# A change to a kernel

A Trainium2 kernel in raw Bass. Each change is traced through the code before it is run; then its result is given, and at the end why.

## The inputs

From the reference program:

~~~python
kernel_name = 'mk_xattn_ffn_d1_seqx_r4_2b3bef'
~~~

The reference program's inputs, by name, type and shape:

~~~text
x: float32 [8, 512, 512]
ctx_2048: float32 [8, 1601, 512]
L0_xattn_wq: float32 [512, 512]
L0_xattn_bq: float32 [512]
L0_xattn_wkv: float32 [1024, 512]
L0_xattn_bkv: float32 [1024]
L0_xattn_wp: float32 [512, 512]
L0_xattn_bp: float32 [512]
L0_ffn_w_gate: float32 [512, 8]
L0_ffn_wi_0: float32 [8, 512, 256]
L0_ffn_wi_1: float32 [8, 512, 256]
L0_ffn_wo: float32 [8, 256, 512]
~~~

## The kernel

This version passes the check below. Parts that the changes do not touch are left out, as marked.

~~~python
import itertools
from contextlib import ExitStack, contextmanager
import concourse.bass as bass
from concourse import mybir
F32 = mybir.dt.float32
F16 = mybir.dt.float16
BF16 = mybir.dt.bfloat16
I32 = mybir.dt.int32
U32 = mybir.dt.uint32
ALU = mybir.AluOpType
ACT = mybir.ActivationFunctionType
AX = mybir.AxisListType
P = 128
B, N, C = 8, 512, 512
M = 1601
H, DH = 16, 32
E, TOPK, FF = 8, 2, 256
CC = C // P
QT = N // P
HB = P // DH
NBLK = H // HB
# ... lines 22 to 32 left out
        def sem(name):
            sems.append(held.enter_context(nc.semaphore(name)))
            return sems[-1]
# ... lines 36 to 42 left out
        self.eng, self.sem, self.n = eng, sem, 0
# ... lines 44 to 80 left out
TERMS = 3
GROUP = 2
GROUPS = -(-KT // GROUP)
SLOTS = HB * GROUPS
UNITS = B * NBLK
LAST = UNITS * SLOTS
LAG = 3
NP = 4
KEY_CUTS = [0, 512, 896, 1280, M]
RANGE_TILES = [range(KEY_CUTS[r] // P, -(-KEY_CUTS[r + 1] // P)) for r in range(4)]
STACK_CUTS = [0, KEY_CUTS[3], M]
LATE_GROUP = KEY_CUTS[3] // (GROUP * P)
JOB_ORDER = [("k", 0), ("k", 1), ("v", 0), ("k", 2), ("v", 1), ("k", 3), ("v", 2), ("v", 3)]
FIRST_ORDER = [("k", 0), ("k", 1), ("k", 2), ("v", 0), ("v", 1), ("k", 3), ("v", 2), ("v", 3)]
FIRST_JOBS = [28, 31, 34, 37, 39, 43, 45, 47]
FIRST_QUERIES = [29, 36, 38, 40]
FIRST_CONTEXT = [10, 16, 26, 40]
NRAW = 4
BANKS = 3
SUM_LOW, SUM_HIGH = 0.5, float(2 ** 20)
OUT_HIGH = 1e30
TT = B * N // P
TILES = (B * N * TOPK + E * (P - 1)) // P
assert B * N * TOPK % P == 0
def group_tiles(g):
    return range(GROUP * g, min(GROUP * g + GROUP, KT))
def rows_of(kt):
    return P if kt < KT - 1 else TAIL
def steps_of(job):
    kind, _, r = job
    width = KEY_CUTS[r + 1] - KEY_CUTS[r] if kind == "k" else P
    return [width] * (TERMS * CC * (1 if kind == "k" else len(RANGE_TILES[r])))
OUT_SLOTS = dict(load=-6, bias=-2, round=0, ints=3, turn=6, stats=22)
OUT_SLOTS_END = dict(load=0, bias=4, round=0, ints=1, turn=2, stats=8)
NORM_SLOTS = dict(centre=0, high=1, low=2, xn_turn=7, xn_store=6)
NORM_SLOTS_END = dict(centre=0, high=1, low=2, xn_turn=3, xn_store=3)
QUANT_SLOTS = dict(q_round=0, q_ints=3, q_turn=6)
QUANT_SLOTS_FIRST = dict(q_round=0, q_ints=1, q_turn=2)
FOLLOWS = {
    "gate": dict(logits=1), "project": dict(y=1, x2=2, x2_store=8), "turn": dict(turned=1, project=4),
    "xn_turn": dict(xn_copy=1, gate=4), "q_turn": dict(q_turned=1), "q_project": dict(q_u=1, q_high=4, q_low=5, q_store=8),
    "wp_turn": dict(wp_copy=1), "wp_row": dict(wp_spread=1),
}
FOLLOWS_END = {
    "gate": dict(logits=1), "project": dict(y=1, x2=2, x2_store=3), "turn": dict(turned=1, project=2),
    "xn_turn": dict(xn_copy=1, gate=2), "q_turn": dict(q_turned=1), "q_project": dict(q_u=1, q_high=2, q_low=3, q_store=5),
    "wp_turn": dict(wp_copy=1), "wp_row": dict(wp_spread=1),
}
FIRST, END = -64, LAST + 48
class Plan:
    def __init__(self):
        self.table = {}
        for b in range(B):
            main = b > 0
            at = NBLK * (b - 1) * SLOTS if main else FIRST
# ... lines 136 to 149 stand in the diff
                self.put("q_project", b, kb, at + (82 + 6 * kb if main else FIRST_QUERIES[kb]))
            at = NBLK * (b + 1) * SLOTS
            main = b + 1 < B
            self.put("scales", b, 0, at + (26 if main else 10))
            self.put("aggregate", b, 0, at + (88 if main else 29))
            self.put("norm", b, 0, at + (88 if main else 29))
            for m in range(QT):
                self.put("amax", b, m, at + (18 + 2 * m if main else 6 + m))
                for name, d in (OUT_SLOTS if main else OUT_SLOTS_END).items():
                    self.put(name, b, m, at + d + (28 + 12 * m if main else 11 + 3 * m))
                for name, d in (NORM_SLOTS if main else NORM_SLOTS_END).items():
# ... lines 161 to 167 stand in the diff
        self.end = {}
        for u in range(UNITS):
            new = [(kind, u, r) for kind, r in (JOB_ORDER if u else FIRST_ORDER)]
            if u == 0:
                for job in new:
                    at = FIRST + FIRST_JOBS[new.index(job)]
                    slices.setdefault(at, []).extend((job, m) for m in range(len(steps_of(job))))
                    self.end[job] = at
                continue
            at = (u - 1) * SLOTS
            load = [len(group_tiles(s % GROUPS)) for s in range(SLOTS)]
            total = sum(sum(steps_of(job)) for job in new)
            slot_end = [sum(load[:s + 1]) * total / sum(load) for s in range(SLOTS)]
            spent = 0
            for job in new:
                for m, step in enumerate(steps_of(job)):
                    spent += step
                    s = at + min(sum(e < spent - 0.5 for e in slot_end), SLOTS - 1)
                    slices.setdefault(s, []).append((job, m))
                self.end[job] = s
        for job, s in self.end.items():
            self.put(job[0] + "_ends", job[1], job[2], s + 1)
            if job[0] == "k" and job[2] >= 2:
                self.put("stack", job[1], job[2] - 2, s + 3)
        for v in range(UNITS):
            self.put("normalise", v, 0, (v + 1) * SLOTS + (16 if v % NBLK == 2 else 5))
            self.put("queries", v, 0, (v - 1) * SLOTS + 16 if v else FIRST + 35)
        for name, x in (("small", 5), ("wq_scale", 11), ("wq_ints", 19), ("wq_turn", 20), ("wq_copy", 27), ("sx_turn", 21),
                        ("sx_copy", 26), ("kv_high_k", 17), ("kv_low_k", 25), ("kv_high_v", 30), ("kv_low_v", 33),
                        ("wp_scale", 48), ("wp_ints", 50), ("wp_row", 50)):
            self.put(name, 0, 0, FIRST + x)
        for half in range(2):
            self.put("wp_turn", 0, half, FIRST + 52 + half)
        self.work, self.bank, self.turn, self.finish = {}, {}, {}, {}
        free_from, count = [FIRST] * BANKS, [0] * BANKS
        waiting, alone_until = [], FIRST
        def start(job, until):
            n = min(range(BANKS), key=lambda n: free_from[n])
            self.bank[job], self.turn[job] = n, count[n]
            count[n] += 1
            free_from[n] = until
        for s in range(FIRST, END):
            inside = 0 <= s < LAST
            for job, m in slices.get(s, []):
                if m == 0:
                    assert min(free_from) <= s, (job, s)
                    start(job, self.end[job] + (3 if inside else 2))
                self.work.setdefault(s, []).append((job, m))
                if m == len(steps_of(job)) - 1:
                    self.finish[job] = len(self.finish) + 1
            for kind in FOLLOWS:
                waiting += [(kind, b, m) for b, m in self.at(kind, s)]
            while waiting and min(free_from) <= s and (not inside or alone_until <= s):
                job = waiting.pop(0)
                start(job, s + (4 if inside else 2))
                alone_until = s + 4
                self.finish[job] = len(self.finish) + 1
                self.work.setdefault(s, []).append((job, None))
                for name, d in (FOLLOWS if inside else FOLLOWS_END)[job[0]].items():
                    self.put(name, job[1], job[2], s + d)
        assert not waiting
    def put(self, name, b, m, s):
        assert FIRST <= s < END, (name, b, m, s)
        self.table.setdefault((name, s), []).append((b, m))
    def at(self, name, s):
        return self.table.get((name, s), [])
def attention_pass(nc, k, t):
    plan = Plan()
    with phase(nc) as (block, sem):
        scores, shifted, lows, used = (sem("a_" + x) for x in ("scores", "exp", "lows", "used"))
        projected, highs = sem("a_projected"), sem("a_highs")
        free = [sem(f"a_free{n}") for n in range(BANKS)]
        keys_in = [[sem(f"a_keys_in{h}{n}") for n in range(2)] for h in range(2)]
        queries_in = [sem(f"a_queries_in{n}") for n in range(2)]
        ctx_in = [sem(f"a_ctx_in{n}") for n in range(NRAW)]
        ctx_high, ctx_split = sem("a_ctx_high"), sem("a_ctx_split")
        out_copied, inverted, out_step, out_ready, dve_step = (
            sem("a_" + x) for x in ("out_copied", "inverted", "out_step", "out_ready", "dve_step"))
        x_in = [sem(f"a_x_in{n}") for n in range(2)]
        measured, q_measured, padded = sem("a_measured"), sem("a_q_measured"), sem("a_padded")
        rounded, o_ints, biased, x2_ready, rooted, centred, xn_high, xn_low = (
            sem("a_" + x) for x in ("rounded", "o_ints", "biased", "x2_ready", "rooted", "centred", "xn_high", "xn_low"))
        x2_out = [sem(f"a_x2_out{m}") for m in range(QT)]
        xn_out = [sem(f"a_xn_out{n}") for n in range(2)]
        q_in, q_rooted, q_centred, q_scaled, q_rounded, q_ints, q_high, q_low, sx_out, sx_in = (
            sem("a_" + x) for x in ("q_in", "q_rooted", "q_centred", "q_scaled", "q_rounded", "q_ints", "q_high",
                                    "q_low", "sx_out", "sx_in"))
        q_out = [sem(f"a_q_out{n}") for n in range(2)]
        scaled = sem("a_scaled")
        first_split = sem("a_first_split")
        first_in, first_keys = [sem(f"a_first_in{n}") for n in range(CC)], sem("a_first_keys")
        biases_in, rows_in, biases, gate_high, kv_in, kv_high, kv_low = (
            sem("a_" + x) for x in ("biases_in", "rows_in", "biases", "gate_high", "kv_in", "kv_high", "kv_low"))
        wq_in, wq_rounded, wq_ints, wq_turned, wq_copied, wp_in, wp_rounded, wp_ints, sx_cut, sx_turned, sx_made = (
            sem("a_" + x) for x in ("wq_in", "wq_rounded", "wq_ints", "wq_turned", "wq_copied", "wp_in", "wp_rounded",
                                    "wp_ints", "sx_cut", "sx_turned", "sx_made"))
        kv_raw = t["p"]
        wq_raw, wp_raw = t["o_full"]
        sx_diag, wp_diag = (t["x_in"][n][:, :].rearrange("p (t n) -> p t n", t=QT) for n in range(2))
        w_q = [[t["p_low"][2 * n + half][:, :].bitcast(BF16).rearrange("p (t c) -> p t c", t=2) for half in range(2)]
               for n in range(2)]
        wq_ps = t["ps_s"][0][:, :].bitcast(BF16).rearrange("p (c o) -> p c o", c=CC)
        def high_of(kind, u, r):
            return 8 * u + (JOB_ORDER if u else FIRST_ORDER).index((kind, r)) + 1
        def wait_matmuls(eng, job):
            eng.wait_ge(projected, plan.finish[job])
        def wait_freed(eng, job):
            eng.wait_ge(free[plan.bank[job]], plan.turn[job] + 1)
        def freed(job):
            return free[plan.bank[job]]
        def bank(job):
            return t["ps_p"][plan.bank[job]]
        def token_rows(a, b, m):
            return a[(b * QT + m) * P:(b * QT + m + 1) * P, :]
        def wait_split(eng, count):
            if count <= CC:
                eng.wait_ge(first_split, count)
            else:
                eng.wait_ge(ctx_split, count - CC)
        def load_context(eng, b, n, landed):
            p = b * 4 * CC + n
            r, c = n // CC, n % CC
            a, e = KEY_CUTS[r], KEY_CUTS[r + 1]
            if p >= NRAW:
                wait_split(eng, p - NRAW + 1)
            eng.dma_start(t["ctx_raw"][p % NRAW][:, 0:e - a],
                          t["ctx_t"][b, c * P:(c + 1) * P, a:e]).then_inc(landed[p % NRAW], 16)
        def stack_keys(eng, u, h, heads, landed):
            wait_freed(eng, ("k", u, 2 + h))
            a, e = STACK_CUTS[h], STACK_CUTS[h + 1]
            for j in heads:
                for s in range(TERMS):
                    eng.dma_start(t["k_stack"][u % 2][s * DH:(s + 1) * DH, j, a:e],
                                  t["k_parts"][j * DH:(j + 1) * DH, s % 2, a:e]).then_inc(landed, 16)
        def wait_keys(eng, u, h):
            by_pool = TERMS * HB // 2 if u % 2 == 0 and h == 0 else 0
            eng.wait_ge(keys_in[h][u % 2], 16 * (TERMS * HB * (u // 2 + 1) - by_pool))
            if u == 0 and h == 0:
                eng.wait_ge(first_keys, 16 * by_pool)
        def context_low(eng, b, n):
            r, c = n // CC, n % CC
            a, e = KEY_CUTS[r], KEY_CUTS[r + 1]
            p = b * 4 * CC + n
            eng.wait_ge(ctx_high, p + 1)
            eng.tensor_tensor(t["ctx"][:, 1, c, a:e], t["ctx_raw"][p % NRAW][:, 0:e - a], t["ctx"][:, 0, c, a:e],
                              ALU.subtract).then_inc(ctx_split if p >= CC else first_split, 1)
        @block.sync
        def _(sp):
            def load_queries(v):
                sp.wait_ge(q_out[v % 2], 32 * (v // 2 + 1))
                if v >= 2:
                    sp.wait_ge(scores, SLOTS * (v - 1))
                b, kb = v // NBLK, v % NBLK
                for s in range(TERMS):
                    sp.dma_start(t["q_stack"][v % 2][s * DH:(s + 1) * DH, :, :],
                                 t["q_t"][1 if s == 2 else 0, kb, :, b * N:(b + 1) * N]
                                 .rearrange("(j d) n -> d j n", d=DH)).then_inc(queries_in[v % 2], 16)
            for s in range(FIRST, END):
                for b, _ in plan.at("q_load", s):
                    if b >= 1:
                        for n in range(2):
                            sp.wait_ge(q_out[n], 32 * (NBLK // 2) * b)
                    sp.dma_start(t["xm"][:, :, :],
                                 t["x"][b * N:(b + 1) * N, :].rearrange("(t p) c -> p t c", p=P)).then_inc(q_in, 16)
                    if b == 0:
                        sp.dma_start(wq_raw[:, :, :], t["wq"].rearrange("(t p) c -> p t c", p=P)).then_inc(wq_in, 16)
                        for part in range(2):
                            for c in range(CC):
                                sp.dma_start(kv_raw[c][:, part * C:(part + 1) * C],
                                             t["wkv_t"][c * P:(c + 1) * P, part * C:(part + 1) * C]).then_inc(kv_in, 16)
                for u, h in plan.at("stack", s):
                    stack_keys(sp, u, h, range(HB) if u or h else range(HB // 2), keys_in[h][u % 2])
# ... lines 340 to 347 stand in the diff
                    sp.wait_ge(q_scaled, 2 * b + 1)
                    with nc.allow_non_contiguous_dma(reason="one scale for each token"):
                        sp.dma_start(t["sx"][b * N:(b + 1) * N].rearrange("(t p) -> p t", p=P),
                                     t["q_scale"][:, :]).then_inc(sx_out, 16)
                for b, _ in plan.at("sx_load", s):
                    sp.wait_ge(sx_out, 16 * b)
                    wait_freed(sp, ("q_project", b - 1, NBLK - 1))
                    sp.dma_start(t["sx_row"][:, :],
                                 t["sx"][b * N:(b + 1) * N][None, :].to_broadcast([P, N])).then_inc(sx_in, 16)
                for b, kb in plan.at("q_store", s):
                    i = b * NBLK + kb
                    sp.wait_ge(q_low, i + 1)
                    sp.dma_start(t["q_t"][:, kb, :, b * N:(b + 1) * N].rearrange("s p n -> p s n"),
                                 t["q_parts"][i % 2][:, :, :]).then_inc(q_out[i % 2], 16)
                    sp.dma_start(t["q_full"][kb, :, b * N:(b + 1) * N], t["xm"][:, kb, :]).then_inc(q_out[i % 2], 16)
                for b, m in plan.at("load", s):
                    i = b * QT + m
                    if i >= 2:
                        sp.wait_ge(x2_ready, i - 1)
                    else:
                        wait_freed(sp, ("wp_row", 0, 0))
                    sp.dma_start(t["x_in"][i % 2][:, :], token_rows(t["x"], b, m)).then_inc(x_in[i % 2], 16)
                for b, m in plan.at("x2_store", s):
                    sp.wait_ge(x2_ready, b * QT + m + 1)
                    sp.dma_start(token_rows(t["x2"], b, m), t["o_full"][b % 2][:, m, :]).then_inc(x2_out[m], 16)
                for b, m in plan.at("xn_store", s):
                    i = b * QT + m
                    sp.wait_ge(xn_low, i + 1)
                    sp.dma_start(token_rows(t["xn"], b, m),
                                 t["xn_parts"][i % 2][:, :, :].rearrange("p s c -> p (s c)").bitcast(F32)).then_inc(xn_out[i % 2], 16)
            for n in range(2):
                sp.wait_ge(xn_out[n], 16 * B * QT // 2)
        @block.tensor
        def _(pe):
            def do_scores(s):
                v, j, g = s // SLOTS, s % SLOTS // GROUPS, s % GROUPS
                if s >= 2:
                    pe.wait_ge(shifted, s - 1)
                if s % SLOTS == 0:
                    wait_keys(pe, v, 0)
                    pe.wait_ge(queries_in[v % 2], 16 * TERMS * (v // 2 + 1))
                if s % SLOTS == LATE_GROUP:
                    wait_keys(pe, v, 1)
                for n, kt in enumerate(group_tiles(g)):
                    r = rows_of(kt)
                    mm = pe.matmul(t["ps_s"][s % 2][0:r, n * N:(n + 1) * N],
                                   t["k_stack"][v % 2][0:TERMS * DH, j, kt * P:kt * P + r],
                                   t["q_stack"][v % 2][0:TERMS * DH, j, :], start=True, stop=True)
                mm.then_inc(scores, 1)
            def begin(job):
                if plan.turn[job] >= 1:
                    pe.wait_ge(freed(job), plan.turn[job])
            def project_keys(job, m):
                _, u, r = job
                c, term = m // TERMS, m % TERMS
                w_part, x_part = (0, 0, 1)[term], (0, 1, 0)[term]
                c0, a, e = u % NBLK * P, KEY_CUTS[r], KEY_CUTS[r + 1]
                if m == 0:
# ... lines 406 to 408 left out
                    wait_split(pe, CC * (4 * (u // NBLK) + r + 1))
# ... lines 410 to 413 left out
            def project_values(job, m):
# ... lines 415 to 417 left out
                c0 = C + u % NBLK * P
# ... lines 419 to 446 left out
            def turn_normed(job):
# ... lines 448 to 452 left out
                for part in range(2):
                    for c in range(CC):
                        at = (part * CC + c) * P
                        mm = pe.transpose(ps[:, at:at + P], t["xn_parts"][i % 2][:, part, c * P:(c + 1) * P],
                                          k["id16"][:, :])
                mm.then_inc(projected, 1)
            def project_gate(job):
# ... lines 460 to 462 left out
                for part in range(2):
                    for c in range(CC):
                        mm = pe.matmul(bank(job)[:, 0:2 * E], t["xn_t"][(b * QT + m) % 2][:, part, c, :], t["gate"][:, c, :],
                                       start=(part == 0 and c == 0), stop=(part == 1 and c == CC - 1))
# ... lines 467 to 485 left out
            def do_values(s):
                v, j, g = s // SLOTS, s % SLOTS // GROUPS, s % GROUPS
# ... lines 488 to 492 left out
                for n, kt in enumerate(group_tiles(g)):
# ... lines 494 to 497 left out
                    for low, part in enumerate((p_high, t["p_low"][s % NP])):
                        for q in range(QT):
                            mm = pe.matmul(t["ps_o"][:, q * VC:(q + 1) * VC],
                                           part[0:r, n * N + q * P:n * N + (q + 1) * P], val,
# ... lines 502 to 522 left out
            for s in range(FIRST, END):
# ... lines 524 to 555 left out
                    elif job[0] == "wp_row":
                        spread_wp(job)
                    else:
                        project_queries(job)
                if LAG <= s < LAST + LAG:
                    do_values(s - LAG)
        @block.scalar
        def _(act):
            def exponentials(s):
                g = s % GROUPS
                tiles = group_tiles(g)
                r = rows_of(tiles[-1])
                act.wait_ge(scores, s + 1)
                if s == 0:
                    act.wait_ge(kv_low, 2 * CC)
                if s >= NP:
                    act.wait_ge(used, s - NP + 1)
                act.activation(t["p"][s % NP][0:r, 0:len(tiles) * N], t["ps_s"][s % 2][0:r, 0:len(tiles) * N],
                               ACT.Exp, scale=float(DH) ** -0.5 / WSCALE).then_inc(shifted, 1)
            def keys_high(u, r):
                a, e = KEY_CUTS[r], KEY_CUTS[r + 1]
                wait_matmuls(act, ("k", u, r))
                if u == 0 and r == 0:
                    act.wait_ge(biases, 1)
                if u >= 1 and r == 0:
                    wait_keys(act, u - 1, 0)
                if u >= 1 and r == 3:
                    wait_keys(act, u - 1, 1)
                act.activation(t["k_parts"][:, 0, a:e], bank(("k", u, r))[:, 0:e - a], ACT.Identity,
                               bias=t["bk"][:, u % NBLK:u % NBLK + 1]).then_inc(highs, 1)
            def values_high(u, r):
                tiles = RANGE_TILES[r]
                wait_matmuls(act, ("v", u, r))
                if u >= 2 and r == 0:
                    act.wait_ge(used, SLOTS * (u - 1))
                act.copy(t["v"][u % 2][:, tiles[0]:tiles[-1] + 1, :, :].rearrange("p t h c -> p (t h) c")[:, :, 0:DH],
                         bank(("v", u, r))[:, 0:len(tiles) * P].rearrange("p (t d) -> p t d", d=DH)).then_inc(highs, 1)
            def copy_out(head):
                v, j = head // HB, head % HB
                act.wait_ge(used, GROUPS * (head + 1))
                if j == 0 and v >= 2:
                    act.wait_ge(out_ready, v - 1)
                act.copy(t["o_sums"][v % 2][:, j, :, :],
                         t["ps_o"][:, 0:QT * VC].rearrange("p (q c) -> p q c", q=QT)).then_inc(out_copied, 1)
            def context_high(b, n):
                p = b * 4 * CC + n
                r, c = n // CC, n % CC
                a, e = KEY_CUTS[r], KEY_CUTS[r + 1]
                if p < CC:
                    act.wait_ge(first_in[p], 16)
                else:
                    act.wait_ge(ctx_in[p % NRAW], 16 * (p // NRAW))
                if b >= 1 and c == 0:
                    wait_matmuls(act, ("v", NBLK * b - 1, r))
                act.copy(t["ctx"][:, 0, c, a:e], t["ctx_raw"][p % NRAW][:, 0:e - a]).then_inc(ctx_high, 1)
            def split_high(part):
                for c in range(CC):
                    act.wait_ge(kv_in, 16 * (part * CC + c + 1))
                    act.mul(t["wkv"][:, 0, c, part * C:(part + 1) * C], kv_raw[c][:, part * C:(part + 1) * C],
                            WSCALE).then_inc(kv_high, 1)
            def weight_ints(n, raw, rounded, ints):
                act.wait_ge(rounded, 1)
                for half in range(2):
                    act.activation(w_q[n][half][:, :, :], raw[:, 2 * half:2 * half + 2, :], ACT.Identity,
                                   bias=t["unround"][:, 0:1]).then_inc(ints, 1)
            with nc.allow_non_contiguous_dma(reason="one bias for each partition"):
                act.dma_start(t["bk"][:, :], t["bkv"][0:C].rearrange("(k p) -> p k", p=P)).then_inc(biases_in, 16)
                act.dma_start(t["bq"][:, :], t["bq_in"].rearrange("(k p) -> p k", p=P)).then_inc(biases_in, 16)
            act.dma_start(t["gate_raw"][:, :, :], t["w_gate"].rearrange("(c p) e -> p c e", p=P)).then_inc(rows_in, 16)
            act.dma_start(t["bv_row"][:, :], t["bkv"][C:2 * C][None, :].to_broadcast([P, C])).then_inc(rows_in, 16)
            act.dma_start(t["bp_row"][:, :], t["bp"][None, :].to_broadcast([P, C])).then_inc(rows_in, 16)
            for s in range(FIRST, END):
                for _ in plan.at("kv_high_k", s):
                    split_high(0)
                for _ in plan.at("kv_high_v", s):
                    split_high(1)
                for _ in plan.at("wq_ints", s):
                    weight_ints(0, wq_raw, wq_rounded, wq_ints)
                for _ in plan.at("wp_ints", s):
                    weight_ints(1, wp_raw, wp_rounded, wp_ints)
                if s > LAG and (s - LAG) % GROUPS == 0 and s <= LAST + LAG:
                    copy_out((s - LAG) // GROUPS - 1)
                if 0 <= s < LAST:
                    exponentials(s)
                for u, r in plan.at("k_ends", s):
                    keys_high(u, r)
                for u, r in plan.at("v_ends", s):
                    values_high(u, r)
                for b, n in plan.at("context", s):
                    context_high(b, n)
                for b, m in plan.at("q_centre", s):
                    act.wait_ge(q_rooted, b + 1)
                    act.activation(t["xm"][:, m, :], t["xm"][:, m, :], ACT.Identity,
                                   bias=t["q_nmean"][:, m:m + 1]).then_inc(q_centred, 1)
                for b, m in plan.at("q_round", s):
                    act.wait_ge(q_scaled, 2 * b + 2)
                    act.activation(t["xm"][:, m, :], t["xm"][:, m, :], ACT.Identity, bias=t["toround"][:, 0:1],
                                   scale=t["q_mul"][:, m:m + 1]).then_inc(q_rounded, 1)
                for b, m in plan.at("q_ints", s):
                    i = b * QT + m
                    act.wait_ge(q_rounded, i + 1)
                    if i >= 1:
                        wait_matmuls(act, ("q_turn", (i - 1) // QT, (i - 1) % QT))
                    act.activation(t["xq"][:, :], t["xm"][:, m, :], ACT.Identity,
                                   bias=t["unround"][:, 0:1]).then_inc(q_ints, 1)
                for b, m in plan.at("q_turned", s):
                    job = ("q_turn", b, m)
                    wait_matmuls(act, job)
                    if b >= 1 and m == 0:
                        wait_matmuls(act, ("q_project", b - 1, NBLK - 1))
                    act.copy(t["xq_t"][:, :, m * P:(m + 1) * P],
                             bank(job)[:, :].bitcast(BF16)[:, 0:C].rearrange("p (c n) -> p c n", c=CC)).then_inc(freed(job), 1)
                for b, kb in plan.at("q_high", s):
                    i = b * NBLK + kb
                    wait_freed(act, ("q_project", b, kb))
# ... lines 671 to 715 left out
        def _(dve):
# ... lines 717 to 725 left out
            def keys_low(u, r):
# ... lines 727 to 729 left out
                dve.scalar_tensor_tensor(out=t["k_parts"][:, 1, a:e], in0=bank(job)[:, 0:e - a],
                                         scalar=t["bk"][:, u % NBLK:u % NBLK + 1], in1=t["k_parts"][:, 0, a:e],
# ... lines 732 to 769 left out
            def split_low(part):
                for c in range(CC):
                    a, e = part * C, (part + 1) * C
                    dve.wait_ge(kv_high, part * CC + c + 1)
# ... lines 774 to 777 left out
            for s in range(FIRST, END):
# ... lines 779 to 818 left out
                if s > LAG + 2 and (s - LAG - 2) % SLOTS == 0 and s <= LAST + LAG + 2:
                    invert((s - LAG - 2) // SLOTS - 1)
# ... lines 821 to 835 left out
                for b, m in plan.at("q_amax", s):
                    dve.wait_ge(q_centred, b * QT + m + 1)
                    done(dve.tensor_reduce(t["q_amax"][:, m:m + 1], t["xm"][:, m, :], AX.X, ALU.max,
                                           apply_absolute_value=True))
                for b, _ in plan.at("q_scales", s):
# ... lines 841 to 844 left out
                    done(dve.tensor_tensor(t["tmp"][:, :], t["q_amax"][:, :], t["q_rstd"][:, :], ALU.mult))
# ... lines 846 to 865 left out
                for b, kb in plan.at("q_low", s):
                    i = b * NBLK + kb
# ... lines 868 to 871 left out
                for b, m in plan.at("amax", s):
                    dve.wait_ge(out_ready, NBLK * (b + 1))
# ... lines 874 to 883 left out
                    wait_matmuls(dve, job)
                    dve.scalar_tensor_tensor(out=t["o_full"][b % 2][:, m, :], in0=bank(job)[:, :],
                                             scalar=t["so"][:, m:m + 1], in1=t["sp_row"][:, :], op0=ALU.mult,
                                             op1=ALU.mult).then_inc(freed(job), 1)
                for b, m in plan.at("stats", s):
                    dve.wait_ge(x2_ready, b * QT + m + 1)
                    done(dve.bn_stats(t["st"][:, QT + m, :], t["o_full"][b % 2][:, m, :]))
                for b, _ in plan.at("aggregate", s):
                    mv = t["moments"][:, b * QT:(b + 1) * QT, :]
                    for m in range(QT):
                        last = dve.bn_aggr(mv[:, m, :], t["st"][:, QT + m, :])
                    done(last)
                    if b >= 1:
                        dve.wait_ge(xn_high, b * QT)
                    guess_inverse(mv[:, :, 1], t["var"][:, :], t["rstd"][:, :]).then_inc(measured, 1)
                for b, m in plan.at("low", s):
                    i = b * QT + m
                    dve.wait_ge(rooted, b + 1)
                    dve.wait_ge(xn_high, i + 1)
                    dve.scalar_tensor_tensor(out=t["xn_parts"][i % 2][:, 1, :], in0=t["o_full"][b % 2][:, m, :],
                                             scalar=t["rstd"][:, m:m + 1], in1=t["xn_parts"][i % 2][:, 0, :],
                                             op0=ALU.mult, op1=ALU.subtract).then_inc(xn_low, 1)
                for b, m in plan.at("logits", s):
                    job = ("gate", b, m)
                    wait_matmuls(dve, job)
                    dve.tensor_reduce(t["logits"][:, b * QT + m, :],
                                      bank(job)[:, 0:2 * E].rearrange("p (two e) -> p e two", two=2), AX.X,
                                      ALU.add).then_inc(freed(job), 1)
        @block.gpsimd
        def _(pool):
            out_done = Steps(pool, out_step)
            def normalise(v):
                b, kb = v // NBLK, v % NBLK
                sums, out = t["o_sums"][v % 2], t["o_full"][b % 2][:, :, kb * P:(kb + 1) * P]
                heads = out.rearrange("p q (j d) -> p j q d", d=DH)
                pool.wait_ge(out_copied, HB * (v + 1))
                if kb == 0 and b >= 2:
                    pool.wait_ge(xn_low, QT * (b - 1))
                out_done(pool.tensor_tensor(heads, sums[:, :, :, 0:DH], sums[:, :, :, DH:2 * DH], ALU.add))
                pool.wait_ge(inverted, v + 1)
                out_done(pool.tensor_tensor(heads, heads, t["o_inv"][:, v, :, :, None].to_broadcast([P, HB, QT, DH]),
                                            ALU.mult))
                pool.tensor_tensor(out, out, t["bv_row"][:, None, kb * P:(kb + 1) * P].to_broadcast([P, QT, P]),
                                   ALU.add).then_inc(out_ready, 1)
            def inverse_std(v, rstd):
                r = t["rstd_tmp"][:, :]
                for n in range(3):
                    out_done(pool.tensor_tensor(r, rstd, rstd, ALU.mult))
                    out_done(pool.tensor_tensor(r, r, v, ALU.mult))
                    out_done(pool.tensor_scalar(r, r, -0.5, 1.5, ALU.mult, ALU.add))
                    last = pool.tensor_tensor(rstd, rstd, r, ALU.mult)
                    if n < 2:
                        out_done(last)
                return last
            for s in range(FIRST, END):
# ... lines 939 to 952 stand in the diff
                        pool.wait_ge(q_centred, b * QT)
                        pool.wait_ge(q_scaled, 2 * b)
                    out_done(pool.tensor_scalar(t["q_nmean"][:, :], t["q_mv"][:, :, 0], -1.0, None, ALU.mult))
                    inverse_std(t["q_var"][:, :], t["q_rstd"][:, :]).then_inc(q_rooted, 1)
                for b, _ in plan.at("norm", s):
                    mv = t["moments"][:, b * QT:(b + 1) * QT, :]
                    pool.wait_ge(measured, b + 1)
                    if b >= 1:
                        pool.wait_ge(xn_low, b * QT)
                    out_done(pool.tensor_scalar(t["nmean"][:, :], mv[:, :, 0], -1.0, None, ALU.mult))
                    inverse_std(t["var"][:, :], t["rstd"][:, :]).then_inc(rooted, 1)
                for v, _ in plan.at("normalise", s):
                    normalise(v)
                for b, m in plan.at("bias", s):
                    i = b * QT + m
                    pool.wait_ge(x_in[i % 2], 16 * (i // 2 + 1))
                    pool.tensor_tensor(t["x_in"][i % 2][:, :], t["x_in"][i % 2][:, :], t["bp_row"][:, :],
                                       ALU.add).then_inc(biased, 1)
                for b, m in plan.at("x2", s):
                    i = b * QT + m
                    wait_freed(pool, ("project", b, m))
                    pool.wait_ge(biased, i + 1)
                    pool.tensor_tensor(t["o_full"][b % 2][:, m, :], t["o_full"][b % 2][:, m, :], t["x_in"][i % 2][:, :],
                                       ALU.add).then_inc(x2_ready, 1)
def attention(nc, k, t):
    with ExitStack() as held:
        sb = lambda name, shape, dt=F32: sbuf(nc, held, "a_" + name, shape, dt)
        t = dict(t)
        t["ctx"] = sb("ctx", [P, 2, CC, KT * P], F16)
        t["ctx_raw"] = [sb(f"ctx_raw{n}", [P, 512]) for n in range(NRAW)]
        t["v"] = [sb(f"v{n}", [P, KT, HB, VC], F16) for n in range(2)]
        t["k_stack"] = [sb(f"k_stack{n}", [TERMS * DH, HB, M], F16) for n in range(2)]
        t["k_parts"] = sb("k_parts", [P, 2, M], F16)
        t["p"] = [sb(f"p{n}", [P, GROUP * N]) for n in range(NP)]
        t["p_low"] = [sb(f"p_low{n}", [P, GROUP * N], F16) for n in range(NP)]
        t["q_stack"] = [sb(f"q_stack{n}", [TERMS * DH, HB, N], F16) for n in range(2)]
        t["o_sums"] = [sb(f"o_sums{n}", [P, HB, QT, VC]) for n in range(2)]
        t["o_full"] = [sb(f"o_full{n}", [P, QT, C]) for n in range(2)]
        t["oq"], t["oq_t"] = sb("oq", [P, C], BF16), sb("oq_t", [P, CC, P], BF16)
        t["x_in"] = [sb(f"x_in{n}", [P, C]) for n in range(2)]
        t["xn_parts"] = [sb(f"xn_parts{n}", [P, 2, C], F16) for n in range(2)]
        t["xn_t"] = [sb(f"xn_t{n}", [P, 2, CC, P], F16) for n in range(2)]
        t["xm"], t["xq"], t["xq_t"] = sb("xm", [P, QT, C]), sb("xq", [P, C], BF16), sb("xq_t", [P, CC, N], BF16)
        t["q_parts"] = [sb(f"q_parts{n}", [P, 2, N], F16) for n in range(2)]
        t["sx_row"], t["unround"] = sb("sx_row", [P, N]), sb("unround", [P, 1])
        t["toround"] = sb("toround", [P, 1])
        t["gate_raw"] = sb("gate_raw", [P, CC, E])
        t["w_amax"], t["w_scale"], t["w_inv"] = (sb(n, [P, 2, CC]) for n in ("w_amax", "w_scale", "w_inv"))
        t["st"], t["q_mv"] = sb("st", [P, 2 * QT, 6]), sb("q_mv", [P, QT, 2])
        for name in ("q_nmean", "q_rstd", "q_amax", "q_scale", "q_mul", "tmp", "o_amax", "so", "o_mul", "nmean", "rstd",
                     "var", "q_var", "rstd_tmp"):
            t[name] = sb(name, [P, QT])
        t["ps_s"] = [held.enter_context(nc.psum_tensor(f"ps_s{n}", [P, GROUP * N], F32)) for n in range(2)]
        t["ps_o"] = banks(nc, held, ["ps_o"])[0]
        t["ps_p"] = banks(nc, held, [f"ps_p{n}" for n in range(BANKS)])
# ... lines 1008 to 1035 left out
def attention_with_maximum(nc, k, t):
    ROUNDS = [range(0, 8), range(8, KT)]
    with ExitStack() as held:
# ... lines 1039 to 1054 left out
        with nc.Fori(0, B) as b, nc.Fori(0, NBLK) as kb, phase(nc) as (block, sem):
# ... lines 1056 to 1063 left out
            def _(sp):
                sp.dma_start(ctx[:, :, :], t["ctx_t"][bass.ds(b, 1), :, :].rearrange("a (c p) n -> p (a c) n", p=P)).then_inc(loaded, 16)
                for n in range(2):
                    sp.dma_start(w[:, n, :, :], t["wkv_t"][:, bass.ds(kb * P + n * C, P)].rearrange("(c p) f -> p c f", p=P)).then_inc(loaded, 16)
# ... lines 1068 to 1165 left out
def project_outputs(nc, k, t):
    with ExitStack() as held:
# ... lines 1168 to 1182 left out
        with nc.Fori(0, B // ROUNDS) as i, phase(nc) as (block, sem):
# ... lines 1184 to 1311 left out
            def _(pe):
# ... lines 1313 to 1332 left out
                for n in range(ROUNDS):
# ... lines 1334 to 1351 left out
                    for m in range(QT):
                        for part in range(2):
                            for c in range(CC):
                                last = pe.matmul(ps_g[:, m * 2 * E:(m + 1) * 2 * E],
                                                 parts_t[:, part, c, m * P:(m + 1) * P], t["gate"][:, c, :],
                                                 start=(part == 0 and c == 0), stop=(part == 1 and c == CC - 1))
# ... lines 1358 to 1362 left out
def route(nc, k, t):
    with ExitStack() as held, phase(nc) as (block, sem):
# ... lines 1365 to 1367 left out
        def weight_piece(e, n, part):
            return t["wi"][:, e, part, 2 * n:2 * n + 2, :] if n < 2 else t["wo"][:, e, part, :, :]
# ... lines 1370 to 1405 left out
        before = sb("before", [P, P])
# ... lines 1407 to 1605 left out
def run_experts(nc, k, t):
    with ExitStack() as held, phase(nc) as (block, sem):
# ... lines 1608 to 1613 left out
        it = [sb(f"it{n}", [P, 2, MB, P], F16) for n in range(2)]
# ... lines 1615 to 1630 left out
        def _(pool):
# ... lines 1632 to 1647 left out
            def scatter(n):
                pool.wait_ge(added, n + 1)
                pool.indirect_dma_start(
                    out=t["out"][:, :], out_offset=bass.IndirectOffsetOnAxis(ap=t["targets"][:, n:n + 1], axis=0),
                    in_=z[n % NZ][:, :], in_offset=None,
                    bounds_check=B * N - 1, oob_is_err=False).then_inc(z_out[n % NZ], 16)
# ... lines 1654 to 1670 left out
        def _(pe):
# ... lines 1672 to 1691 left out
            def turn_inner(n):
# ... lines 1693 to 1695 left out
                for part in range(2):
                    for m in range(MB):
                        at = (part * MB + m) * P
                        last = pe.transpose(ps_i[n % 2][:, at:at + P], parts[n % 2][:, part, m * P:(m + 1) * P],
# ... lines 1700 to 1787 left out
def program(nc, x, ctx_t, wq, bq, wkv_t, bkv, wp, bp, w_gate, wi_0, wi_1, w_out, out):
    x = x.rearrange("b n c -> (b n) c")
    out = out.rearrange("b n c -> (b n) c")
    t = {"x": x, "out": out, "ctx_t": ctx_t, "wkv_t": wkv_t, "bkv": bkv, "bq_in": bq, "wi_0": wi_0, "wi_1": wi_1,
         "w_out": w_out, "wq": wq, "wp": wp, "bp": bp, "w_gate": w_gate}
    for name, shape, dt in (
        ("q_full", (NBLK, P, B * N), F32),
        ("q_t", (2, NBLK, P, B * N), F16),
        ("sx", (B * N,), F32),
        ("o", (B * N, C), F32),
        ("xr", (B * N, 2 * C), F32),
# ... lines 1799 to 1802 left out
    with ExitStack() as held:
# ... lines 1804 to 1810 left out
        with ExitStack() as outputs:
# ... lines 1812 to 1815 left out
            with ExitStack() as early:
                t["wkv"] = sbuf(nc, early, "wkv", [P, 2, CC, 2 * C], F16)
                t["wq_t"] = sbuf(nc, early, "wq_t", [P, CC, C], BF16)
                t["bk"], t["bv_row"] = sbuf(nc, early, "bk", [P, NBLK], F32), sbuf(nc, early, "bv_row", [P, C], F32)
                t["sq"], t["bq"] = (sbuf(nc, early, n, [P, NBLK], F32) for n in ("sq", "bq"))
# ... lines 1821 to 1832 left out
def kernel(**inputs):
# ... lines 1834 to 1847 left out
    args.append(nc.dram_tensor("out_0_dram", (B, N, C), F32, kind="ExternalOutput").ap())
# ... lines 1849 to 1851 left out
~~~

## The check

Each version is built for the chip and then run in the instruction-level simulator with its race detector on. The run must end, and the outputs must be finite and agree with the reference within bounds. A version can fail by a data race, a semaphore race, a deadlock, NaN or inf, wrong values, a read of memory that it has not written, or a refusal by the build. The simulator fills memory that was never written with NaN and refuses most reads of bytes that still belong to an earlier tile. The race detector takes semaphore waits and drains, with what follows from them, as order. Queue order serves between TensorE's matmuls and transposes, except in the row-tile case below; on another engine it does not order a compute instruction's write after an earlier compute instruction's read, whatever the distance. It also counts as data races, when nothing orders them, two engines on one PSUM bank and 32-partition quadrant, reads included; two matmuls from different row tiles of one tiling mode into one bank and quadrant; and two Pool instructions in which different Q7 cores both read or both write the same 16 partitions, the cores being counted from each operand's start partition. A wait on an engine's compute instruction covers its earlier compute instructions. Most reads of SBUF or PSUM bytes last written under another tensor's name are refused, padding included.

## Change 1, to the kernel above

~~~diff
--- before.py
+++ after.py
@@ -136,14 +136,14 @@
             self.put("q_load", b, 0, at)
             self.put("q_aggregate", b, 0, at + (14 if main else 9))
             self.put("q_norm", b, 0, at + (15 if main else 9))
-            self.put("q_scales", b, 0, at + (34 if main else 20))
+            self.put("q_scales", b, 0, at + (31 if main else 20))
             if main:
                 self.put("sx_store", b, 0, at + 36)
                 self.put("sx_load", b, 0, at + 58)
             for m in range(QT):
                 self.put("q_stats", b, m, at + (6 + 2 * m if main else 6))
-                self.put("q_centre", b, m, at + (24 + 2 * m if main else 13))
-                self.put("q_amax", b, m, at + (27 + 2 * m if main else 18))
+                self.put("q_centre", b, m, at + (21 + 2 * m if main else 13))
+                self.put("q_amax", b, m, at + (24 + 2 * m if main else 18))
                 for name, d in (QUANT_SLOTS if main else QUANT_SLOTS_FIRST).items():
                     self.put(name, b, m, at + d + (36 + 12 * m if main else 21 + m))
             for kb in range(NBLK):
@@ -161,7 +161,7 @@
                     self.put(name, b, m, at + d + (100 + 8 * m if main else 30 + 3 * m))
             for r in range(4):
                 for c in range(CC):
-                    at = (NBLK * b - 2) * SLOTS + (12, 19, 25, 31)[r] + (0, 2, 3, 5)[c] if b else FIRST + FIRST_CONTEXT[r]
+                    at = (NBLK * b - 2) * SLOTS + 13 + 7 * r + (0, 2, 3, 5)[c] if b else FIRST + FIRST_CONTEXT[r]
                     self.put("context", b, CC * r + c, at)
                     self.put("context_load", b, CC * r + c, at - 6 if b else FIRST + (0, 4, 12, 42)[r])
         slices = {}
@@ -340,8 +340,6 @@
                 for v, _ in plan.at("queries", s):
                     load_queries(v)
                 for b, n in plan.at("context_load", s):
-                    if b or n >= CC:
-                        load_context(sp, b, n, ctx_in)
                     if b == 0 and n == 2 * CC - 1:
                         sp.dma_start(wp_raw[:, :, :], t["wp"].rearrange("(t p) c -> p t c", p=P)).then_inc(wp_in, 16)
                 for b, _ in plan.at("sx_store", s):
@@ -939,14 +937,17 @@
                 if s == 0:
                     pool.wait_ge(rows_in, 48)
                 for b, n in plan.at("context_load", s):
-                    if b == 0 and n < CC:
-                        load_context(pool, b, n, first_in)
+                    if b == 0 and n < 2 * CC:
+                        load_context(pool, b, n, first_in if n < CC else ctx_in)
                 for u, h in plan.at("stack", s):
                     if u == 0 and h == 0:
                         stack_keys(pool, u, h, range(HB // 2, HB), first_keys)
                 for b, n in plan.at("context", s):
                     if b >= 1 or n >= CC:
                         context_low(pool, b, n)
+                        ahead = b * 4 * CC + n + NRAW
+                        if ahead < B * 4 * CC:
+                            load_context(pool, ahead // (4 * CC), ahead % (4 * CC), ctx_in)
                 for b, _ in plan.at("q_norm", s):
                     pool.wait_ge(q_measured, b + 1)
                     if b >= 1:
~~~

### Trace

1. The diff, hunk by hunk.
 - Hunk 1: for `main` batches, `q_scales` goes from slot +34 to +31, `q_centre` from 24+2m to 21+2m, `q_amax` from 27+2m to 24+2m. Touches `xm`, `q_amax`, `q_scale`, `q_mul`, `tmp`, and semaphores `q_centred`, `q_scaled`.
 - Hunk 2: for b ≥ 1, context range bases (12, 19, 25, 31) become 13, 20, 27, 34. Touches `ctx`, `ctx_raw`, `ctx_high`, `ctx_split`.
 - Hunk 3: SP issues no context loads; its `wp_raw` load stays.
 - Hunk 4: Pool issues loads p = 0..7 at `context_load`, and load p+4 after each of its own `context_low(p)`.

2. Is every context piece loaded exactly once? B·4·CC = 128 pieces. Pool preloads p = 0..3 on `first_in` and p = 4..7 on `ctx_in`. Pool runs `context_low` for p = 4..127, giving `ahead` = 8..131, cut by `if ahead < B * 4 * CC` to 8..127. There is no gap and no duplicate. At p = 12, `ahead` = 16, so b = 1, n = 0. At p = 123, `ahead` = 127. At p = 124 there is no load.

3. Semaphore values. ACT waits `ctx_in[p % NRAW], 16 * (p // NRAW)`. For p = 4 that is 16 on `ctx_in[0]`, met by load 4. For p = 8 it is 32, met by loads 4 and 8. For p = 127 it is 496 = 31 loads on `ctx_in[3]` (7, 11, ..., 127). Could load p+4 fill the count of load p? It waits for split p, and `context_low(p)` waits `ctx_high, p + 1`, which ACT reaches only past its wait for load p. One load per semaphore is in flight, which is what the Trainium skill's DMA page asks for.

4. Is `ctx_raw[p % 4]` free when overwritten? For `ahead` = 8, `wait_split(eng, 5)` becomes `ctx_split` ≥ 1, incremented by `context_low(4)`. That Pool read is therefore complete, not merely issued, and it follows ACT's read through `ctx_high` ≥ 5. For p = 4..7 the wait is `first_split` ≥ 1..4, raised by `context_low` of p = 0..3. Pool skips those (`if b >= 1 or n >= CC`), so their caller stands in left-out lines. Both readers are covered.

5. Can Pool's new wait at FIRST+4 close a cycle? Pool now stands there until `first_split` = 4, whose work belongs to slot FIRST+10. The Pool work held back begins with `q_norm` at FIRST+9, which raises `q_rooted`. The printed ACT consumer is `q_centre` at FIRST+13, after ACT's context at FIRST+10. Loads 0..3 were issued at FIRST+0, before the wait. DVE before FIRST+10 has `small` (5), `q_stats` (6) and `q_aggregate` (9); their bodies are left out, but Pool produces nothing in those slots for them. `q_scales` at FIRST+20 is later. `q_norm` needs `q_measured` from DVE slot 9, before the split. No cycle appears.

6. The rest of the opening. At FIRST+16 Pool does lows 4..7 and loads 8..11. At FIRST+26 it does lows 8..11 and loads 12..15. At FIRST+40 it does lows 12..15 and loads 16..19. ACT's contexts at 16, 26 and 40 each need loads issued by Pool in an earlier slot. Between 26 and 40 Pool has its half of `stack` for u = 0, h = 0: `end` of ("k",0,2) is FIRST+34, so the stack falls at FIRST+37 and waits `wait_freed` of that job. It needs only ranges 0 to 2 of context, already split. ("k",0,3) at FIRST+43 needs range 3, after 40. This closes too.

7. Context against PE in a main batch. KT = 13, GROUPS = 7, SLOTS = 28. ACT at c = 0 waits ("v", 4b−1, r), whose matmuls run in the slots of unit 4b−2. Costs: k0 6144, k1 4608, v0 6144, k2 4608, v1 4608, k3 321·12 = 3852, v2 4608, v3 4608; total 39180. The load total is 52, so one load unit is 753.5.
 - v0 ends at 16896/753.5 = 22.42; the cumulative load reaches 23 in slot 11. Context r = 0 starts at 13.
 - v1 ends at 34.66; 36 is reached in slot 18. Context starts at 20.
 - v2 ends at 45.88; 47 is reached in slot 24. Context starts at 27.
 - v3 ends at slot 27. Context starts at 34.
 ACT never waits for a PE job of a later slot.

8. Are those pieces ready before the next keys? Keys of unit 4b start at offset 28 for r = 0 (last context piece 18), 28+4 = 32 for r = 1 (last 25), 28+11 = 39 for r = 2 (last 32), 28+18 = 46 for r = 3 (last 39). PE waits with `wait_split(pe, CC * (4 * (u // NBLK) + r + 1))` anyway, so the data are ordered. Slots within a batch rise strictly (18 < 20, 25 < 27, 32 < 34), so p order holds on ACT and Pool.

9. Steady loads: piece p+4 has the same c, seven slots later, and Pool issues its load right after low p. Across batches, range 3 of b loads range 0 of b+1 far ahead. Could Pool be stuck in between on something ACT does later? `normalise` at 5 or 16 waits for ACT's copy at offset 3 and `invert` at 5; `bias` waits for SP's load; `x2` waits for a freed bank. These point to equal or earlier slots.

10. What went with SP's removed waits? The `wp_raw` load at FIRST+4 no longer follows `first_split`; its target is `o_full[1]`, whose first printed writer in this pass is that load. `stack_keys` keeps `wait_freed`; that bank release follows the keys matmuls, issued after the scores of u−2, and TensorE's completion order covers their reads of `k_stack`. `load_queries` keeps `scores`, `q_load` both `q_out` counts, `sx_load` its `sx_out` and freed bank, `load` its `x2_ready` or `wp_row`. None leaned on the context waits.

11. Query slots. `q_norm` at 15 precedes centre at 21, 23, 25, 27; amax at 24, 26, 28, 30; scales at 31; `sx_store` and the first `q_round` at 36. ACT waits `q_rooted`, DVE waits `q_centred, b * QT + m + 1`, and the reductions stay wrapped in `done`. `tmp` is also plausibly used by `scales` at +26, but 31 still comes after it, as 34 did. The lines guarding `q_scale` and `q_mul` against the previous batch are left out; the previous batch's last `q_round` is at offset 72 of its 112-slot window.

12. Is a Pool DMA legal here? `ctx_t` and `ctx_raw` are F32 with no cast, 128 partitions, rows of 321 to 512 elements, target SBUF. The skill's DMA page lets GpSimd issue plain copies, and its full increment of 16 still means that all data landed. Each destination slice lies within 512 columns. DVE two-port modes can delay descriptor writing, which costs time only.

13. Weighing: no printed access lacks an order and no cycle appears. The riskiest new access is Pool's load of p+4 over `ctx_raw[p % 4]`, directly behind its own read; `wait_split(eng, p - NRAW + 1)` closes it, together with `ctx_high` inside `context_low`. The second risk, the early `first_split` wait at FIRST+4, holds back nothing the splits need in the printed code. The remaining doubt lies in unseen DVE lines. The forecast is a pass.

Verdict before the run: it passes the check (chance of passing: 90 in 100).

### Result

The version failed with a semaphore race.

~~~text
SemaphoreRace: Activation (I-26951) waits for semaphore $170 a_kv_in >= 16, which can be met by SP (I-91) (incremented it to 16) and also by SP (I-98) (incremented it to 128): on hardware the wait may pass after either.
~~~

## Trying a fix

The message says that ACT's first wait of `split_high(0)`, `a_kv_in >= 16`, can be met by SP's I-91 or by its I-98, which brings the count to 128. In `q_load`, SP starts eight `kv_raw` loads on that one semaphore with no wait between them, so 16 names no particular load. Before the change, ACT's context at FIRST+16 waited on `ctx_in` for loads that SP issued after those eight; that wait covered them before FIRST+17. Hunks 3 and 4 moved these loads to Pool, and step 10 looked only at waits made by SP. A repair must order ACT after the loads it reads. Waiting for all 8 * 16 = 128 does so for both parts and leaves the context loads on Pool. The other printed DMA counts are full or ordered.

~~~diff
--- before.py
+++ after.py
@@ -609,5 +609,5 @@
             def split_high(part):
                 for c in range(CC):
-                    act.wait_ge(kv_in, 16 * (part * CC + c + 1))
+                    act.wait_ge(kv_in, 16 * 2 * CC)
                     act.mul(t["wkv"][:, 0, c, part * C:(part + 1) * C], kv_raw[c][:, part * C:(part + 1) * C],
                             WSCALE).then_inc(kv_high, 1)
~~~

At 128 every increment of `kv_in` is counted, so none can stand in for another, and each `kv_raw` half has landed before `act.mul` reads it. The eight loads are started at FIRST+0 without any wait, so the larger count cannot deadlock. The remaining risk is a left-out line that also leaned on the moved context loads, for example through `wp_in` or a store's semaphore; the printed chains show none, so a pass is likely. Chance of passing: 86 in 100.

The patched version passed the check.

The run confirms that counting all eight loads closes the fault, and it showed no second one; the patched version was not run on a chip. The patch cures the fault but adds more order than needed: each `act.mul` of part 0 now also waits for the four part 1 loads, an order that the passing kernel had only through ACT's `ctx_in` waits. The change itself is kept whole. A semaphore for each part, raised in `q_load`, would be the narrower place to mend.

## Why change 1 failed

A partial count over DMA loads is sound only if each increment it leaves out is ordered after the wait or after those it counted, or if the count is already met by increments ordered before the wait. Here none of these held. The passing kernel was protected by an earlier wait on later SP loads. On a chip the old counts could do harm: the Trainium skill's DMA page says that loads in flight sharing one semaphore can let a wait pass early, so `act.mul` could read stale `kv_raw`. Not run there.

The trace in hindsight. Step 10 asked too little. It checked what SP lost with its removed waits, and never asked what ACT had learned by waiting on the moved SP loads. Step 3 applied the one-load-in-flight rule to `ctx_in` and stopped; `kv_in`, with its partial counts over loads issued together, was never visited.

The printed slots show the gap: `kv_high_k` is at FIRST+17 and `FIRST_CONTEXT[1]` is 16, while the context loads of range 1, which that slot waits for, are at FIRST+4. After the change, ACT's waits on `first_in` and `ctx_in` before slot FIRST+17 name Pool loads only. Step 13's "no printed access lacks an order" is therefore false. The recounted arithmetic of steps 2, 7 and 8 holds, and the patched version passed with all of the change's hunks in place.

To carry over. When DMAs move from one issuing queue to another, list every engine that waited on them and check which earlier DMAs of the old queue those waits covered, first of all where several loads in flight share one semaphore with partial counts.
